# Attention output epilogue for the second sequence of each chunk: moving its scaling and residual add from the vector engine to the scalar engine and GpSimd

A Trainium2 kernel in raw Bass, reviewed for correctness before it was run.

## The reference

~~~python
import numpy as np
import jax
import jax.numpy as jnp
def _softmax(x, axis=-1):
    return jax.nn.softmax(x, axis=axis)
def _gelu(x):
    return jax.nn.gelu(x, approximate=True)
def _silu(x):
    return jax.nn.silu(x)
def _sigmoid(x):
    return jax.nn.sigmoid(x)
def _layernorm(x, axis=-1, eps=1e-05):
    m = jnp.mean(x, axis=axis, keepdims=True)
    v = jnp.var(x, axis=axis, keepdims=True)
    return (x - m) / jnp.sqrt(v + eps)
def _scatter_add(tgt, idx, src, axis=0):
    return tgt.at[idx].add(src)
def _segment_sum(src, seg, n):
    return jax.ops.segment_sum(src, seg, n)
kernel_name = 'mk_prb_d1_jaxref_r8_69f707'
def setup_inputs(seed: int=0):
    np.random.seed(seed)
    _w = jnp.asarray
    def _L0_attn_setup():
        import jax, jax.numpy as jnp
        import numpy as np
        B, S, D = (8, 256, 128)
        EPS = 1e-07
        def _loc_weights(steps):
            idx = jnp.arange(steps)
            location = jnp.abs(idx[None, :] - idx[:, None]).astype(jnp.float32)
            lw = 1.0 / (location + EPS) * (location != 0).astype(jnp.float32)
            return lw
        key = jax.random.key(seed)
        kx, kw = jax.random.split(key)
        x = jax.random.normal(kx, (B, S, D), dtype=jnp.float32)
        limit = float(np.sqrt(6.0 / (D + D)))
        W = jax.random.uniform(kw, (D, D), dtype=jnp.float32, minval=-limit, maxval=limit)
        b = jnp.zeros((D,), dtype=jnp.float32)
        return {'x': x, 'W': W, 'b': b}
    _L0_attn_in = _L0_attn_setup()
    def _L0_ffn_setup():
        import jax, jax.numpy as jnp
        import numpy as np
        BS, SLEN, DIM = (1, 256, 128)
        NUM_EXPERTS, TOP_K = (8, 2)
        HID = 176
        def _masked_grouped_mm(x, w, onehot):
            g = jnp.einsum('tk,gnk->tgn', x, w, preferred_element_type=jnp.float32)
            return jnp.einsum('tgn,tg->tn', g, onehot)
        def moe_forward(x, gate_w, expert_bias, w_up, w_down, shared_w_up, shared_w_down):
            bs, slen, dim = x.shape
            xf = x.reshape(-1, dim)
            scores = jax.nn.sigmoid((xf @ gate_w.T).astype(jnp.float32))
            biased = scores + expert_bias
            _, sel = jax.lax.top_k(biased, TOP_K)
            top_scores = jnp.take_along_axis(scores, sel, axis=-1)
            flat_sel = sel.reshape(-1)
            counts = jnp.bincount(flat_sel, length=NUM_EXPERTS)
            order = jnp.argsort(flat_sel, stable=True)
            scores_sorted = top_scores.reshape(-1)[order]
            token_ids = order // TOP_K
            routed_in = (xf[token_ids] * scores_sorted[:, None]).astype(x.dtype)
            seg = jnp.repeat(jnp.arange(NUM_EXPERTS), counts, total_repeat_length=flat_sel.shape[0])
            onehot = jax.nn.one_hot(seg, NUM_EXPERTS, dtype=jnp.float32)
            h = _masked_grouped_mm(routed_in.astype(jnp.bfloat16), w_up.astype(jnp.bfloat16), onehot)
            h = jnp.square(jax.nn.relu(h.astype(jnp.bfloat16)))
            routed_out = _masked_grouped_mm(h.astype(jnp.bfloat16), w_down.astype(jnp.bfloat16), onehot)
            routed_out = routed_out.astype(jnp.bfloat16).astype(x.dtype)
            hs = jnp.square(jax.nn.relu(xf @ shared_w_up.T))
            shared_out = hs @ shared_w_down.T
            combined = jnp.zeros((flat_sel.shape[0], dim), routed_out.dtype).at[order].set(routed_out)
            out = combined.reshape(-1, TOP_K, dim).sum(axis=1) + shared_out
            return out.reshape(bs, slen, dim)
        key = jax.random.key(seed)
        k = jax.random.split(key, 6)
        s = 0.02
        return {'x': jax.random.normal(k[0], (BS, SLEN, DIM), jnp.float32), 'gate_w': jax.random.normal(k[1], (NUM_EXPERTS, DIM), jnp.float32) * s, 'expert_bias': jnp.zeros((NUM_EXPERTS,), jnp.float32), 'w_up': jax.random.normal(k[2], (NUM_EXPERTS, HID, DIM), jnp.float32) * s, 'w_down': jax.random.normal(k[3], (NUM_EXPERTS, DIM, HID), jnp.float32) * s, 'shared_w_up': jax.random.normal(k[4], (HID, DIM), jnp.float32) * s, 'shared_w_down': jax.random.normal(k[5], (DIM, HID), jnp.float32) * s}
    _L0_ffn_in = _L0_ffn_setup()
    _d = {'L0_attn_x': _L0_attn_in['x'], 'L0_attn_W': _L0_attn_in['W'], 'L0_attn_b': _L0_attn_in['b'], 'L0_ffn_gate_w': _L0_ffn_in['gate_w'], 'L0_ffn_expert_bias': _L0_ffn_in['expert_bias'], 'L0_ffn_w_up': _L0_ffn_in['w_up'], 'L0_ffn_w_down': _L0_ffn_in['w_down'], 'L0_ffn_shared_w_up': _L0_ffn_in['shared_w_up'], 'L0_ffn_shared_w_down': _L0_ffn_in['shared_w_down']}
    _x0 = _d['L0_attn_x']
    _d['L0_attn_x'] = jax.random.normal(jax.random.fold_in(jax.random.key(seed), 1), (16, 256, 128), dtype=_x0.dtype)
    del _x0
    return _d
def reference(L0_attn_x, L0_attn_W, L0_attn_b, L0_ffn_gate_w, L0_ffn_expert_bias, L0_ffn_w_up, L0_ffn_w_down, L0_ffn_shared_w_up, L0_ffn_shared_w_down):
    def _L0_attn_ref(x, W, b):
        import jax, jax.numpy as jnp
        import numpy as np
        B, S, D = (8, 256, 128)
        EPS = 1e-07
        def _loc_weights(steps):
            idx = jnp.arange(steps)
            location = jnp.abs(idx[None, :] - idx[:, None]).astype(jnp.float32)
            lw = 1.0 / (location + EPS) * (location != 0).astype(jnp.float32)
            return lw
        steps = x.shape[1]
        x_tran = jnp.matmul(x, W) + b
        weights = jnp.einsum('bsd,btd->bst', x_tran, x)
        lw = _loc_weights(steps)
        weights = jnp.exp(jnp.tanh(weights * lw))
        off_diag = 1.0 - jnp.eye(steps, dtype=weights.dtype)
        weights = weights * off_diag
        weights = weights / (jnp.sum(weights, axis=-1, keepdims=True) + EPS)
        return jnp.matmul(weights, x)
    def _L0_ffn_ref(x, gate_w, expert_bias, w_up, w_down, shared_w_up, shared_w_down):
        import jax, jax.numpy as jnp
        import numpy as np
        BS, SLEN, DIM = (1, 256, 128)
        NUM_EXPERTS, TOP_K = (8, 2)
        HID = 176
        def _masked_grouped_mm(x, w, onehot):
            g = jnp.einsum('tk,gnk->tgn', x, w, preferred_element_type=jnp.float32)
            return jnp.einsum('tgn,tg->tn', g, onehot)
        def moe_forward(x, gate_w, expert_bias, w_up, w_down, shared_w_up, shared_w_down):
            bs, slen, dim = x.shape
            xf = x.reshape(-1, dim)
            scores = jax.nn.sigmoid((xf @ gate_w.T).astype(jnp.float32))
            biased = scores + expert_bias
            _, sel = jax.lax.top_k(biased, TOP_K)
            top_scores = jnp.take_along_axis(scores, sel, axis=-1)
            flat_sel = sel.reshape(-1)
            counts = jnp.bincount(flat_sel, length=NUM_EXPERTS)
            order = jnp.argsort(flat_sel, stable=True)
            scores_sorted = top_scores.reshape(-1)[order]
            token_ids = order // TOP_K
            routed_in = (xf[token_ids] * scores_sorted[:, None]).astype(x.dtype)
            seg = jnp.repeat(jnp.arange(NUM_EXPERTS), counts, total_repeat_length=flat_sel.shape[0])
            onehot = jax.nn.one_hot(seg, NUM_EXPERTS, dtype=jnp.float32)
            h = _masked_grouped_mm(routed_in.astype(jnp.bfloat16), w_up.astype(jnp.bfloat16), onehot)
            h = jnp.square(jax.nn.relu(h.astype(jnp.bfloat16)))
            routed_out = _masked_grouped_mm(h.astype(jnp.bfloat16), w_down.astype(jnp.bfloat16), onehot)
            routed_out = routed_out.astype(jnp.bfloat16).astype(x.dtype)
            hs = jnp.square(jax.nn.relu(xf @ shared_w_up.T))
            shared_out = hs @ shared_w_down.T
            combined = jnp.zeros((flat_sel.shape[0], dim), routed_out.dtype).at[order].set(routed_out)
            out = combined.reshape(-1, TOP_K, dim).sum(axis=1) + shared_out
            return out.reshape(bs, slen, dim)
        return moe_forward(x, gate_w, expert_bias, w_up, w_down, shared_w_up, shared_w_down)
    x = L0_attn_x
    xn = _layernorm(x, axis=-1)
    x = x + _L0_attn_ref(xn, L0_attn_W, L0_attn_b) + _L0_ffn_ref(xn, L0_ffn_gate_w, L0_ffn_expert_bias, L0_ffn_w_up, L0_ffn_w_down, L0_ffn_shared_w_up, L0_ffn_shared_w_down)
    return x
_drawn_inputs = setup_inputs
def setup_inputs(seed=0):
    import zlib
    import numpy as np
    out = dict(_drawn_inputs(seed))
    spreads = {'L0_attn_b': (0.0, 0.8), 'L0_ffn_expert_bias': (0.0, 0.8)}
    factors = {'L0_ffn_gate_w': 8.0,
     'L0_ffn_w_up': 8.0,
     'L0_ffn_w_down': 8.0,
     'L0_ffn_shared_w_up': 3.717,
     'L0_ffn_shared_w_down': 3.457}
    for name, (base, spread) in spreads.items():
        noise = np.random.default_rng([zlib.crc32(name.encode()), seed]).standard_normal(out[name].shape)
        drawn = base * np.exp(spread * noise) if base else spread * noise
        out[name] = jnp.asarray(drawn.astype(out[name].dtype))
    for name, factor in factors.items():
        out[name] = (out[name] * factor).astype(out[name].dtype)
    return out
~~~

## The kernel before

This version passed the check below.

Parts that the change does not touch are left out, as marked.

~~~python
from contextlib import ExitStack
import concourse.bass as bass
from concourse import mybir
ALU = mybir.AluOpType
ACT = mybir.ActivationFunctionType
F32 = mybir.dt.float32
BF16 = mybir.dt.bfloat16
U16 = mybir.dt.uint16
I32 = mybir.dt.int32
U32 = mybir.dt.uint32
P = 128
D = 128
S = 256
E = 8
HID = 176
TAIL = HID - P
NH = E * HID
KT = NH // P
Q = 2
TILES = 4
CH = TILES * P
LN_EPS = 1e-5
ATT_EPS = 1e-7
W_AT, REST_AT, B_AT, EB_AT, EARLY = 0, D, D + 64, D + 65, D + 65 + E
SUP_AT, SDOWN_AT, STAIL_AT, LATE = 0, P, P + D, P + D + D
def moe_attention_kernel(nc, x, early, late, up, down, out):
    NCH = x.shape[0]
    with ExitStack() as ctx:
        def sb(name, shape, dt=F32):
            return ctx.enter_context(nc.sbuf_tensor(name, shape, dt))
        def ps(name, shape, dt=F32):
            return ctx.enter_context(nc.psum_tensor(name, shape, dt))
        def sem(name):
            return ctx.enter_context(nc.semaphore(name))
# ... lines 35 to 54 left out
        unused = sb("unused", [P, 2])
        x_sb = sb("x_sb", [P, NCH, TILES, D])
        stats = sb("stats", [P, 2, TILES, 6])
        meanvar = sb("meanvar", [P, 2, TILES, 2])
        var_eps = sb("var_eps", [P, TILES])
        neg_mean = sb("neg_mean", [P, 2, TILES])
        rstd = sb("rstd", [P, 2, TILES])
        xn = sb("xn", [P, NCH, TILES, D + 2])
        xnT = sb("xnT", [P, 4, CH])
        xnTb = sb("xnTb", [P, 4, CH], BF16)
        planes = sb("planes", [P, 2, 2, TILES, D], U16)
        planesT = sb("planesT", [P, 2, 2, CH], U16)
        projT = sb("projT", [P, 2, CH])
        weighted = sb("weighted", [P, 2, Q, 2 * S])
        probs = sb("probs", [P, 2, Q, 2 * S])
        rowsum = sb("rowsum", [P, Q, 2])
        rownorm = sb("rownorm", [P, Q, 2])
        scaled = sb("scaled", [P, 2, 2, D])
        resid = sb("resid", [P, 2, TILES, D])
        final = sb("final", [P, NCH, TILES, D])
        gate_sign = sb("gate_sign", [P, 1])
        expneg = sb("expneg", [P, S])
        onep = sb("onep", [P, TILES, E])
        scores = sb("scores", [P, TILES, E])
        biased = sb("biased", [P, TILES, 2 * E])
        top8 = sb("top8", [P, TILES, E])
        pair = sb("pair", [P, TILES, E])
        marked = sb("marked", [P, TILES, 2 * E])
        hot = sb("hot", [P, TILES, E])
        gates = sb("gates", [P, 2, TILES, E])
        gated = sb("gated", [P, TILES, NH], BF16)
        hidden = sb("hidden", [P, TILES, NH], BF16)
        hiddenT = sb("hiddenT", [P, 2, TILES, KT, P], BF16)
        srelu = sb("srelu", [P, 2, CH])
# ... lines 89 to 120 left out
        tanh_done, exp_done, masked = sem("tanh_done"), sem("exp_done"), sem("masked")
        attn_made, attn_step, attn_taken = sem("attn_made"), sem("attn_step"), sem("attn_taken")
        attn_scaled, first_resid = sem("attn_scaled"), sem("first_resid")
        pool_squared = sem("pool_squared")
        second_scaled, second_resid = sem("second_scaled"), sem("second_resid")
        topk_step, gates_ready = sem("topk_step"), sem("gates_ready")
        h_made, h_taken, squared = sem("h_made"), sem("h_taken"), sem("squared")
# ... lines 128 to 134 left out
        sup_made, sup_taken, sup_squared = sem("sup_made"), sem("sup_taken"), sem("sup_squared")
        out_made, sdown_made, final_ready, stored = sem("out_made"), sem("sdown_made"), sem("final_ready"), sem("stored")
        WARM = 10
        HALF = NH // 2
        PARTS = ((0, 4), (4, 8), (8, KT))
        K = 2
        LOGITS = 64 + E
        BY_DMA = (2, 4, 5, 6, 7)
        MARK = 2.0 ** 127
        def wait(engine, s, value):
            if value > 0:
                engine.wait_ge(s, value)
        def exp_bank(c):
            return small[:, S:2 * S] if c else out_ps[:, CH:CH + S]
        def proj_bank(c):
            return small if c > 1 else side
        def attend_bank(c, q):
            return out_ps[:, CH:2 * CH] if c == 0 and q == 1 else side[:, :]
        LAST = NCH - 1
# ... lines 154 to 192 left out
        def _(sp):
            def load_x(c):
                sp.dma_start(x_sb[:, c, :, :].rearrange("p t d -> p (t d)"), x[c, :, :]).then_inc(x_loaded[c], 16)
            def turn(c, t):
                if c == 0 and t == TILES - 1:
# ... lines 198 to 200 left out
                if c == LAST and t == TILES - 2:
                    sp.wait_ge(third_half_squared, 1)
                wait(sp, out_made, TILES * (c - 2) + t + 1)
                sp.dma_start_transpose(hiddenT[:, c % 2, t, :, :], hidden[:, t, :]).then_inc(hT_loaded[c % 2][t], 16)
            def turn_planes(c):
                sp.wait_ge(planes_split, merges(c))
                wait(sp, xT_merged, merges(c) - 2)
                sp.dma_start_transpose(
                    planesT[:, plane_slot(c), :, :].rearrange("p h (t n) -> p (h t) n", n=P),
                    planes[:, plane_slot(c), :, :, :].rearrange("p h t d -> p (h t d)")
                ).then_inc(planes_turned[plane_slot(c)], 16)
            def store_last(h):
                sp.wait_ge(final_ready, 2 * LAST + h + 1)
                sp.dma_start(out[LAST, :, 2 * h * D:(2 * h + 2) * D],
                             final[:, LAST, 2 * h:2 * h + 2, :].rearrange("p t d -> p (t d)")).then_inc(stored, 16)
            def store_tile(t):
                sp.wait_ge(final_ready, 2 * LAST + TILES - t + 1)
                sp.dma_start(out[LAST, :, t * D:(t + 1) * D], final[:, LAST, t, :]).then_inc(stored, 16)
            def store(c):
                sp.wait_ge(final_ready, 2 * (c + 1))
                sp.dma_start(out[c, :, :], final[:, c, :, :].rearrange("p t d -> p (t d)")).then_inc(stored, 16)
            sp.dma_start(x_sb[:, 0, 0:2, :].rearrange("p t d -> p (t d)"), x[0, :, 0:2 * D]).then_inc(x_first[0], 16)
            load_x(1)
            load_x(2)
# ... lines 225 to 245 left out
        def _(pool):
# ... lines 247 to 253 left out
            def rsqrt(c):
                wait(pool, rstd_ready, c - 1)
                pool.wait_ge(stats_ready, c + 1)
                g.tensor_scalar(var_eps[:, :], meanvar[:, c % 2, :, 1], LN_EPS, 1.0, ALU.add, ALU.mult
                                ).then_inc(rstd_step, 1)
                g.tensor_scalar(neg_mean[:, c % 2, :], meanvar[:, c % 2, :, 0], -1.0, 0.0, ALU.mult, ALU.add
                                ).then_inc(rstd_step, 1)
                pool.wait_ge(rstd_step, 2 * c)
# ... lines 262 to 268 left out
            def normalize(c, at=0, to=TILES):
                pool.wait_ge(rstd_ready, c)
                for t in range(at, to):
                    g.tensor_scalar(xn[:, c, t, 0:D], x_sb[:, c, t, :], neg_mean[:, c % 2, t:t + 1],
                                    rstd[:, c % 2, t:t + 1], ALU.add, ALU.mult).then_inc(xn_ready, 1)
            def normalize_fourth():
                t = TILES - 1
                pool.wait_ge(first_rstd, 1)
                g.tensor_scalar(xn[:, 0, t, 0:D], x_sb[:, 0, t, :], meanvar[:, 0, t, 0:1],
                                rstd[:, 0, t:t + 1], ALU.subtract, ALU.mult).then_inc(fourth_xn_ready, 1)
            def make_gates(c):
                pool.wait_ge(marks_set, c + 1)
                g.tensor_scalar(hot[:, :, :], marked[:, :, 0:E], MARK, None, ALU.is_equal).then_inc(hot_step, 1)
                pool.wait_ge(hot_step, c)
                wait(pool, h_taken, TILES * (c - 1))
                g.tensor_tensor(gates[:, c % 2, :, :], hot[:, :, :], scores[:, :, :], ALU.mult).then_inc(gates_ready, 1)
            def finish_decay():
# ... lines 286 to 290 left out
            def split(c):
                pool.wait_ge(xn_ready, xns(c, TILES - 1))
                wait(pool, planes_turned[plane_slot(c)], planes_count(c) - 16)
                g.tensor_copy(planes[:, plane_slot(c), :, :, :],
                              xn[:, c, :, 0:D].bitcast(U16).rearrange("p t (d h) -> p h t d", h=2)
                              ).then_inc(planes_split, 1)
            def merge(c):
                pool.wait_ge(planes_turned[plane_slot(c)], planes_count(c))
                wait(pool, sup_made, c - 3)
                wait(pool, dots_made, Q * (c - 3))
                wait(pool, xTb_ready, c - 3)
                g.tensor_copy(xnT[:, c % 4, :].bitcast(U16).rearrange("p (n h) -> p h n", h=2),
                              planesT[:, plane_slot(c), :, :]).then_inc(xT_merged, 1)
            def narrow(c):
                if c not in BY_DMA:
                    pool.wait_ge(xT_taken, taken(c))
                else:
                    pool.wait_ge(xT_merged, merges(c))
                if c == 0:
                    pool.wait_ge(first_half_taken, 1)
                wait(pool, h_made, TILES * (c - 3))
                g.tensor_copy(xnTb[:, c % 4, :], xnT[:, c % 4, :]).then_inc(xTb_ready, 1)
            def mask(c, q):
                pool.wait_ge(exp_done, Q * c + q + 1)
                own = probs[:, c % 2, q, :].rearrange("p (n s) -> p n s", s=P)[:, 0:4:3, :]
                g.affine_select(out=own, in_=own, compare_op=ALU.not_equal, fill=0.0, base=0,
                                pattern=[[0, 2], [-1, P]], channel_multiplier=1).then_inc(masked, 1)
            def square_shared(c):
                pool.wait_ge(sup_taken, c + 1)
                wait(pool, sdown_made, c - 1)
                g.tensor_tensor(shidden[:, c % 2, :], srelu[:, c % 2, :], srelu[:, c % 2, :], ALU.mult
                                ).then_inc(sup_squared, 1)
            def add_x(c):
                pool.wait_ge(attn_scaled, c + 1)
                wait(pool, final_ready, 2 * (c - 1))
                g.tensor_tensor(resid[:, c % 2, 0:2, :], scaled[:, c % 2, :, :], x_sb[:, c, 0:2, :], ALU.add
                                ).then_inc(first_resid, 1)
            def add_second_x():
                pool.wait_ge(second_scaled, 1)
                g.tensor_tensor(resid[:, 0, 2:4, :], scaled[:, 1, :, :], x_sb[:, 0, 2:4, :], ALU.add
                                ).then_inc(second_resid, 1)
            def square_rest(c):
                pool.wait_ge(rest_taken, c + 1)
                wait(pool, sdown_made, c - 3)
                g.tensor_tensor(rest_hidden[:, c % 4, :], rest_relu[:, c % 2, :], rest_relu[:, c % 2, :], ALU.mult
                                ).then_inc(rest_squared, 1)
            def square_first_chunk_end():
                pool.wait_ge(h_taken, TILES)
                g.tensor_tensor(hidden[:, TILES - 1, :], gated[:, TILES - 1, :], gated[:, TILES - 1, :], ALU.mult
                                ).then_inc(pool_squared, 1)
            def narrow_ident():
                pool.wait_ge(ident_made, 1)
                g.tensor_copy(ident_b[:, :], ident[:, :]).then_inc(ident_narrowed, 1)
            g.memset(xn[:, :, :, D:D + 2], 1.0).then_inc(ones_set, 1)
            g.dma_start(upT[:, :], up).then_inc(up_cast, 16)
# ... lines 346 to 349 left out
            rsqrt(1)
            normalize(1, 0, 2)
            rsqrt(2)
            normalize(2, 0, 3)
            narrow(1)
            normalize(2, 3, 4)
            split(2)
            mask(0, 0)
            mask(0, 1)
            square_rest(0)
            merge(2)
            square_shared(0)
            mask(1, 0)
            make_gates(1)
            square_first_chunk_end()
            add_second_x()
            mask(1, 1)
            rsqrt(3)
            add_x(0)
            normalize(3)
            narrow(2)
            square_rest(1)
            mask(2, 0)
            make_gates(2)
            square_rest(2)
            narrow_ident()
            add_x(1)
            square_shared(1)
            mask(2, 1)
            narrow(3)
            for k in range(3, NCH + 1):
                f, c = k, k - 1
                if k + 1 < NCH:
                    rsqrt(k + 1)
                    normalize(k + 1)
                    split(k + 1)
                add_x(c)
                if f < NCH:
                    square_rest(f)
                if f < NCH:
                    make_gates(f)
                square_shared(c)
                if f < NCH:
                    mask(f, 0)
                if k + 1 < NCH:
                    merge(k + 1)
                if f < NCH:
                    mask(f, 1)
                if k + 1 < NCH:
                    narrow(k + 1)
        @block.scalar
        def _(act):
            a = nc.scalar
            act.dma_start(x_sb[:, 0, 2:4, :].rearrange("p t d -> p (t d)"), x[0, :, 2 * D:4 * D]).then_inc(x_first[1], 16)
            act.dma_start(early_sb[:, :], early).then_inc(early_loaded, 16)
            def root():
                act.wait_ge(eps_set, 1)
# ... lines 407 to 410 left out
            def take_xT(c):
                act.wait_ge(xT_made, taken(c))
                wait(act, sup_made, c - 3)
                wait(act, dots_made, Q * (c - 3))
                wait(act, xTb_ready, c - 3)
                if c == 0:
                    a.activation(xnT[:, 0, S:CH], dots_ps[:, 0:S], ACT.Copy).then_inc(xT_taken, 1)
                else:
                    a.activation(xnT[:, c % 4, :], small[:, :], ACT.Copy).then_inc(xT_taken, 1)
            def copy_decay():
                act.wait_ge(decay_turned, 1)
                a.activation(decay[:, 2 * P:3 * P], out_ps[:, 0:P], ACT.Copy).then_inc(decay_copied, 1)
            def exp_logits(c):
                act.wait_ge(rest_made, c + 1)
                if c == 0:
                    act.wait_ge(sign_set, 2)
                wait(act, expT_made, c)
                a.activation(expneg[:, :], small[:, 0:S], ACT.Exp, scale=gate_sign[:, :]).then_inc(logits_taken, 1)
            def relu_rest(c):
                act.wait_ge(rest_made, c + 1)
                wait(act, rest_squared, c - 1)
                a.activation(rest_relu[:, c % 2, :], small[:, 0:S], ACT.Relu).then_inc(rest_taken, 1)
            def take_pair(c):
                act.wait_ge(top_found, c + 1)
                if c == 0:
                    act.wait_ge(fillers_set, 2)
                wait(act, marks_set, c)
                a.activation(pair[:, :, 0:2], top8[:, :, 0:2], ACT.Copy).then_inc(pair_set, 1)
            def take_first_proj(half):
                act.wait_ge(early_loaded, 16)
                act.wait_ge(proj_made if half else first_proj_made, 1)
                cols = slice(half * S, (half + 1) * S)
                a.activation(projT[:, 0, cols], side[:, cols], ACT.Identity, bias=b_sb
                             ).then_inc(proj_taken if half else first_proj_taken, 1)
            def take_proj(c):
                act.wait_ge(proj_made, c + 1)
                wait(act, dots_made, Q * (c - 1))
                a.activation(projT[:, c % 2, :], proj_bank(c)[:, :], ACT.Identity, bias=b_sb).then_inc(proj_taken, 1)
            def take_tanh(c, q):
                act.wait_ge(dots_taken, Q * c + q + 1)
                a.activation(weighted[:, c % 2, q, :], weighted[:, c % 2, q, :], ACT.Tanh).then_inc(tanh_done, 1)
            def take_exp(c, q):
                act.wait_ge(tanh_done, Q * c + q + 1)
                wait(act, attn_made, Q * (c - 2) + q + 1)
                a.activation(probs[:, c % 2, q, :], weighted[:, c % 2, q, :], ACT.Exp).then_inc(exp_done, 1)
            def relu_shared(c):
                act.wait_ge(sup_made, c + 1)
                wait(act, sup_squared, c - 1)
                a.activation(srelu[:, c % 2, :], shared_bank(c), ACT.Relu).then_inc(sup_taken, 1)
            def scale_attention(c):
                act.wait_ge(attn_step, 2 * Q * c + 2)
                if c == 1:
                    act.wait_ge(second_resid, 1)
                wait(act, first_resid, c - 1)
                for t in range(2):
                    last = a.activation(scaled[:, c % 2, t, :], side[:, t * (D + 1):t * (D + 1) + D], ACT.Identity,
                                        scale=rownorm[:, 0, t:t + 1])
                last.then_inc(attn_scaled, 1)
            def scale_second():
                act.wait_ge(attn_step, 4)
                for t in range(2):
                    last = a.activation(scaled[:, 1, t, :], attend_bank(0, 1)[:, t * (D + 1):t * (D + 1) + D],
                                        ACT.Identity, scale=rownorm[:, 1, t:t + 1])
                last.then_inc(second_scaled, 1)
            def square_third():
                t = TILES - 2
                act.wait_ge(hT_loaded[(LAST - 1) % 2][t], hT_count(LAST - 1))
                act.wait_ge(half_taken, t + 1)
                a.activation(hidden[:, t, 0:HALF], gated[:, t, 0:HALF], ACT.Square).then_inc(third_half_squared, 1)
                act.wait_ge(h_taken, TILES * LAST + t + 1)
                a.activation(hidden[:, t, HALF:NH], gated[:, t, HALF:NH], ACT.Square).then_inc(squared, 1)
            def square_last():
                t = TILES - 1
                act.wait_ge(hT_loaded[(LAST - 1) % 2][t], hT_count(LAST - 1))
                act.wait_ge(half_taken, TILES)
                a.activation(hidden[:, t, 0:HALF], gated[:, t, 0:HALF], ACT.Square).then_inc(half_squared, 1)
                act.wait_ge(h_taken, TILES * NCH)
# ... lines 488 to 508 left out
            take_tanh(0, 0)
            take_exp(0, 0)
            relu_rest(1)
            exp_logits(1)
            take_proj(1)
            take_tanh(0, 1)
            square(0, 0)
            take_exp(0, 1)
            take_tanh(1, 0)
            square(0, 1)
            relu_shared(0)
            take_pair(1)
            take_exp(1, 0)
            scale_attention(0)
            square(0, 2)
            scale_second()
            relu_rest(2)
            exp_logits(2)
            take_tanh(1, 1)
            take_exp(1, 1)
            scale_attention(1)
            square(1, 0)
            take_proj(2)
            square(1, 1)
            take_pair(2)
            take_tanh(2, 0)
            take_exp(2, 0)
            square(1, 2)
            relu_shared(1)
            take_xT(3)
            take_tanh(2, 1)
            square(1, 3)
            take_exp(2, 1)
            for k in range(3, NCH):
                f, c = k, k - 1
                exp_logits(f)
                relu_rest(f)
                scale_attention(c)
                square(c, 0)
                square(c, 1)
                take_proj(f)
                take_pair(f)
                relu_shared(c)
                square(c, 2)
                take_tanh(f, 0)
                take_exp(f, 0)
                square(c, 3)
                take_tanh(f, 1)
                take_exp(f, 1)
            square(LAST, 0)
            scale_attention(LAST)
            relu_shared(LAST)
            square(LAST, 1)
            square_third()
            square_last()
            take_turned(0)
            take_turned(2)
        @block.vector
        def _(dve):
# ... lines 568 to 576 left out
            def decay_distance():
# ... lines 578 to 580 left out
                dve.wait_ge(decay_step, 1)
                v.tensor_scalar(inv_dist[:, :], dist[:, :], ATT_EPS, None, ALU.add).then_inc(decay_step, 1)
                dve.wait_ge(decay_step, 2)
            def decay_inverse(at, to):
                v.reciprocal(decay[:, at:to], inv_dist[:, at:to]).then_inc(inverse_made, 1)
            def norm_stats(c):
                order = (2, 3, 0, 1) if c == 0 else range(TILES)
                if c > 0:
                    dve.wait_ge(x_loaded[c], 16)
                for t in order:
                    if c == 0 and t % 2 == 0:
                        dve.wait_ge(x_first[t // 2], 16)
                    v.bn_stats(stats[:, c % 2, t, :], x_sb[:, c, t, :]).then_inc(stats_step, 1)
                dve.wait_ge(stats_step, TILES * (c + 1))
                if c == 2:
# ... lines 596 to 602 left out
            def normalize_first():
# ... lines 604 to 606 left out
                for t in range(TILES - 1):
                    v.tensor_scalar(xn[:, 0, t, 0:D], x_sb[:, 0, t, :], meanvar[:, 0, t, 0:1],
                                    rstd[:, 0, t:t + 1], ALU.subtract, ALU.mult).then_inc(first_xn_ready, 1)
            def normalize_second(t):
                dve.wait_ge(rstd_ready, 1)
                v.tensor_scalar(xn[:, 1, t, 0:D], x_sb[:, 1, t, :], meanvar[:, 1, t, 0:1],
                                rstd[:, 1, t:t + 1], ALU.subtract, ALU.mult).then_inc(second_xn_ready, 1)
            def take_first_half():
# ... lines 615 to 618 left out
            def route_one(c):
                dve.wait_ge(expT_made, c + 1)
                v.tensor_scalar(onep[:, :, :].rearrange("p (h i) e -> p i h e", h=2),
                                exp_bank(c).rearrange("p (i h n) -> p i h n", i=2, h=2)[:, :, :, 0:E],
                                1.0, None, ALU.add).then_inc(expT_taken, 1)
            def route_scores(c):
                dve.wait_ge(expT_taken, c + 1)
                wait(dve, gates_ready, c)
                if c == 0:
                    dve.wait_ge(decay_copied, 1)
                v.reciprocal(scores_at(c), onep[:, :, :]).then_inc(topk_step, 1)
            def route_bias(c):
# ... lines 631 to 634 left out
                if c == 0:
                    dve.wait_ge(fillers_set, 2)
                v.tensor_tensor(biased[:, :, 0:E], scores_at(c), bias, ALU.add).then_inc(topk_step, 1)
            def route_top(c):
                then(c, 2)
                wait(dve, pair_set, c)
                for t in range(TILES):
                    last = v.max(top8[:, t, :], biased[:, t, 0:E])
                last.then_inc(top_found, 1)
            def route_mark(c):
                dve.wait_ge(pair_set, c + 1)
                wait(dve, hot_step, c - 1)
                for t in range(TILES):
                    last = v.match_replace(marked[:, t, 0:E + 6], pair[:, t, :], biased[:, t, 0:E + 6], MARK)
# ... lines 649 to 653 left out
            def weigh(c, q):
# ... lines 655 to 657 left out
                dve.wait_ge(dots_made, Q * c + q + 1)
                wait(dve, exp_done, Q * (c - 2) + q + 1)
                v.tensor_tensor(weighted[:, c % 2, q, :], dots_bank(c, q), decay[:, :], ALU.mult
                                ).then_inc(dots_taken, 1)
# ... lines 662 to 673 left out
            def gate_halves(t):
                dve.wait_ge(squared, squares(LAST - 1, t))
                for half in range(2):
                    if half == 0:
                        dve.wait_ge(half_made, t + 1)
                        dve.wait_ge(gates_ready, NCH)
                    else:
                        dve.wait_ge(h_made, TILES * LAST + t + 1)
                    cols = slice(half * HALF, (half + 1) * HALF)
                    share = gates[:, LAST % 2, t, half * E // 2:(half + 1) * E // 2].rearrange(
                        "p (e a) -> p e a", a=1).to_broadcast([P, E // 2, HID])
                    v.scalar_tensor_tensor(out=gated[:, t, cols].rearrange("p (e h) -> p e h", e=E // 2),
                                           in0=h_ps[:, cols].rearrange("p (e h) -> p e h", e=E // 2), scalar=0.0,
                                           in1=share, op0=ALU.max, op1=ALU.mult
                                           ).then_inc(h_taken if half else half_taken, 1)
            def attend_sums(c, q):
                dve.wait_ge(attn_made, Q * c + q + 1)
                if q == 0:
                    wait(dve, attn_scaled, c)
                sums = attend_bank(c, q)[:, 0:2 * (D + 1)].rearrange("p (t n) -> p t n", t=2)[:, :, D]
                v.tensor_scalar(rowsum[:, q, :], sums, ATT_EPS, None, ALU.add).then_inc(attn_step, 1)
            def attend_norm(c, q):
                dve.wait_ge(attn_step, 2 * (Q * c + q) + 1)
                v.reciprocal(rownorm[:, q, :], rowsum[:, q, :]).then_inc(attn_step, 1)
            def attend(c):
                dve.wait_ge(attn_step, 2 * (Q * c + 1) + 2)
                for t in range(2):
                    last = v.scalar_tensor_tensor(
                        out=resid[:, c % 2, 2 + t, :], in0=attend_bank(c, 1)[:, t * (D + 1):t * (D + 1) + D],
                        scalar=rownorm[:, 1, t:t + 1], in1=x_sb[:, c, 2 + t, :],
                        op0=ALU.mult, op1=ALU.add)
                last.then_inc(attn_taken, 1)
            def finish(c, h):
                if h == 0:
                    if c == LAST:
                        dve.wait_ge(out_made, TILES * LAST + 2)
                    else:
                        dve.wait_ge(sdown_made, c + 1)
                    dve.wait_ge(first_resid, c + 1)
                else:
                    dve.wait_ge(out_made, TILES * (c + 1))
                    if c == 0:
                        dve.wait_ge(second_resid, 1)
                    else:
                        dve.wait_ge(attn_taken, c)
                v.tensor_tensor(final[:, c, 2 * h:2 * h + 2, :], out_bank(c, h).rearrange("p (t d) -> p t d", t=2),
                                resid[:, c % 2, 2 * h:2 * h + 2, :], ALU.add).then_inc(final_ready, 1)
            def finish_tile(t):
                dve.wait_ge(out_made, TILES * LAST + (TILES if t == 2 else TILES - 1))
                dve.wait_ge(attn_taken, LAST)
                v.tensor_tensor(final[:, LAST, t, :], out_at(LAST, t), resid[:, LAST % 2, t, :], ALU.add
                                ).then_inc(final_ready, 1)
            set_constants()
            decay_distance()
            decay_inverse(0, P)
            decay_inverse(P, P + P // 2)
            norm_stats(0)
            decay_inverse(P + P // 2, 2 * P)
            normalize_first()
            take_first_half()
            norm_stats(1)
            norm_stats(2)
            route_one(0)
            route_scores(0)
            normalize_second(2)
# ... lines 739 to 759 left out
            attend_norm(0, 1)
            gate(1, 0)
            attend_sums(1, 0)
            attend_norm(1, 0)
            norm_stats(3)
            route_one(2)
            gate(1, 1)
            route_scores(2)
            route_bias(2)
            attend_sums(1, 1)
            route_top(2)
            gate(1, 2)
            weigh(2, 0)
            attend_norm(1, 1)
            route_mark(2)
            attend(1)
            finish(0, 0)
            gate(1, 3)
            finish(0, 1)
            weigh(2, 1)
            for k in range(3, NCH):
                f, c, o, g = k, k - 1, k - 2, k + 1
                gate(c, 0)
                attend_sums(c, 0)
                attend_norm(c, 0)
                if g < NCH:
                    norm_stats(g)
                gate(c, 1)
                route_one(f)
                route_scores(f)
                attend_sums(c, 1)
                route_bias(f)
                attend_norm(c, 1)
                attend(c)
                finish(o, 0)
                route_top(f)
                gate(c, 2)
                weigh(f, 0)
                route_mark(f)
                gate(c, 3)
                finish(o, 1)
                weigh(f, 1)
            gate_halves(0)
            attend_sums(LAST, 0)
            attend_norm(LAST, 0)
            gate_halves(1)
            finish(LAST - 1, 0)
            gate_halves(2)
            finish(LAST - 1, 1)
# ... lines 809 to 816 left out
            finish(LAST, 0)
            attend(LAST)
            finish_tile(3)
            finish_tile(2)
        @block.tensor
        def _(pe):
            t_ = nc.tensor
            def transpose_x(c):
# ... lines 825 to 830 left out
                for t in range(TILES):
                    if c == 0 and t < TILES - 1:
                        pe.wait_ge(first_xn_ready, t + 1)
                    elif c == 0:
                        pe.wait_ge(fourth_xn_ready, 1)
                    else:
                        pe.wait_ge(second_xn_ready, t - 1) if c == 1 and t > 1 else pe.wait_ge(xn_ready, xns(c, t))
                    bank, at = (dots_ps, t * P - S) if c == 0 and t >= 2 else (small, t * P)
                    last = t_.transpose(bank[:, at:at + P], xn[:, c, t, 0:D], ident[:, :])
                    if c == 0 and t == 1:
# ... lines 841 to 869 left out
            def project_first(half):
                pe.wait_ge(early_loaded, 16)
                if half:
                    pe.wait_ge(xT_taken, 1)
                else:
                    pe.wait_ge(first_half_taken, 1)
                cols = slice(half * S, (half + 1) * S)
                t_.matmul(side[:, cols], W_sb, xnT[:, 0, cols], start=True, stop=True
                          ).then_inc(proj_made if half else first_proj_made, 1)
            def project(c):
                if c == 1:
# ... lines 881 to 885 left out
            def dots(c, q):
                if c == 0 and q == 0:
                    pe.wait_ge(first_proj_taken, 1)
                else:
                    pe.wait_ge(proj_taken, c + 1)
                if c == 0 and q == 1:
# ... lines 892 to 900 left out
                last.then_inc(dots_made, 1)
            def attend(c, q):
                pe.wait_ge(masked, Q * c + q + 1)
                if c == 0 and q == 0:
                    pe.wait_ge(ones_set, 1)
                if q == 0:
                    if c == 0:
                        pe.wait_ge(proj_taken, 2)
                    elif c == 1:
                        pe.wait_ge(attn_scaled, 1)
                    else:
                        pe.wait_ge(sup_taken, c)
                elif c == 0:
                    pe.wait_ge(dots_taken, 2)
                else:
                    pe.wait_ge(attn_scaled, c + 1)
                for t in range(2):
                    for k in range(2):
                        last = t_.matmul(attend_bank(c, q)[:, t * (D + 1):(t + 1) * (D + 1)],
                                         probs[:, c % 2, q, k * S + t * P:k * S + (t + 1) * P],
                                         xn[:, c, 2 * q + k, 0:D + 1], start=(k == 0), stop=(k == 1))
                last.then_inc(attn_made, 1)
            def shared_main(c):
                if c == 0:
                    pe.wait_ge(late_loaded, 16)
                    pe.wait_ge(gates_ready, 1)
                if c == LAST:
                    pe.wait_ge(proj_taken, c + 1)
                elif c > 0:
                    pe.wait_ge(attn_taken, c)
                t_.matmul(shared_bank(c), supT, xnT[:, c % 4, :], start=True, stop=True).then_inc(sup_made, 1)
            def up_tile(c, t):
                if c == 0 and t == 0:
                    pe.wait_ge(up_cast, 16)
                if t == 0:
                    pe.wait_ge(xTb_ready, c + 1)
                wait(pe, h_taken, TILES * c + t)
                for at in range(0, NH, CH):
                    to = min(at + CH, NH)
                    last = t_.matmul(h_ps[:, at:to], xnTb[:, c % 4, t * P:(t + 1) * P], upT[:, at:to],
                                     start=True, stop=True)
                last.then_inc(h_made, 1)
            def up_by_bank(t):
                if t == 0:
                    pe.wait_ge(xTb_ready, NCH)
# ... lines 946 to 957 left out
            def shared_down_rest(c):
# ... lines 959 to 961 left out
                if c == 0:
                    pe.wait_ge(second_scaled, 1)
                else:
                    pe.wait_ge(final_ready, 2 * (c - 1) if pair_second(c) else 2 * c)
                for i in range(2):
                    for h in range(2):
# ... lines 968 to 973 left out
            def shared_down_main(c):
                pe.wait_ge(sup_squared, c + 1)
                if pair_second(c):
                    pe.wait_ge(final_ready, 2 * c)
                for t in range(TILES):
                    last = t_.matmul(out_at(c, t), shidden[:, c % 2, t * P:(t + 1) * P], sdown_main,
                                     start=False, stop=(t < 2 and c < LAST), skip_group_check=True)
                last.then_inc(sdown_made, 1)
            def down_tile(c, t):
# ... lines 983 to 985 left out
                if t == 0:
                    wait(pe, final_ready, 2 * c - 1)
                pe.wait_ge(hT_loaded[c % 2][t], hT_count(c))
                for j in range(KT):
# ... lines 990 to 1105 left out
def kernel(**inputs):
# ... lines 1107 to 1113 left out
    NB = x.shape[0]
    NCH = NB // Q
# ... lines 1116 to 1133 left out
    for name, a in (("x", x_in), ("early", early), ("late", late), ("up", up), ("down", down)):
        a = _np.ascontiguousarray(a)
        arrays[f"in_{name}"] = a
        args.append(nc.dram_tensor(f"in_{name}", a.shape, _mybir.dt.from_np(a.dtype), kind="ExternalInput").ap())
    args.append(nc.dram_tensor("out_y", (NCH, P, TILES * D), _mybir.dt.float32, kind="ExternalOutput").ap())
# ... lines 1139 to 1143 left out
~~~

## The change

The change takes the second sequence's normalise-and-add-residual step off the busy vector engine for every chunk except the last. The scalar engine scales the attention sums out of PSUM into a new double-buffered `scaled_second`, and GpSimd adds `x_sb` into `resid`. This extends the path that chunk 0 already used. The last chunk keeps the fused vector `attend(LAST)`, and the semaphores `second_scaled`, `second_resid` and `attn_taken` are renumbered to match.

~~~diff
--- before.py
+++ after.py
@@ -69,8 +69,9 @@
         probs = sb("probs", [P, 2, Q, 2 * S])
         rowsum = sb("rowsum", [P, Q, 2])
         rownorm = sb("rownorm", [P, Q, 2])
         scaled = sb("scaled", [P, 2, 2, D])
+        scaled_second = sb("scaled_second", [P, 2, 2, D])
         resid = sb("resid", [P, 2, TILES, D])
         final = sb("final", [P, NCH, TILES, D])
         gate_sign = sb("gate_sign", [P, 1])
         expneg = sb("expneg", [P, S])
@@ -324,11 +325,12 @@
                 pool.wait_ge(attn_scaled, c + 1)
                 wait(pool, final_ready, 2 * (c - 1))
                 g.tensor_tensor(resid[:, c % 2, 0:2, :], scaled[:, c % 2, :, :], x_sb[:, c, 0:2, :], ALU.add
                                 ).then_inc(first_resid, 1)
-            def add_second_x():
-                pool.wait_ge(second_scaled, 1)
-                g.tensor_tensor(resid[:, 0, 2:4, :], scaled[:, 1, :, :], x_sb[:, 0, 2:4, :], ALU.add
+            def add_second_x(c):
+                pool.wait_ge(second_scaled, c + 1)
+                wait(pool, final_ready, 2 * (c - 1))
+                g.tensor_tensor(resid[:, c % 2, 2:4, :], scaled_second[:, c % 2, :, :], x_sb[:, c, 2:4, :], ALU.add
                                 ).then_inc(second_resid, 1)
             def square_rest(c):
                 pool.wait_ge(rest_taken, c + 1)
                 wait(pool, sdown_made, c - 3)
@@ -361,9 +363,9 @@
             square_shared(0)
             mask(1, 0)
             make_gates(1)
             square_first_chunk_end()
-            add_second_x()
+            add_second_x(0)
             mask(1, 1)
             rsqrt(3)
             add_x(0)
             normalize(3)
@@ -373,8 +375,9 @@
             make_gates(2)
             square_rest(2)
             narrow_ident()
             add_x(1)
+            add_second_x(1)
             square_shared(1)
             mask(2, 1)
             narrow(3)
             for k in range(3, NCH + 1):
@@ -387,8 +390,10 @@
                 if f < NCH:
                     square_rest(f)
                 if f < NCH:
                     make_gates(f)
+                if c < LAST:
+                    add_second_x(c)
                 square_shared(c)
                 if f < NCH:
                     mask(f, 0)
                 if k + 1 < NCH:
@@ -458,19 +463,19 @@
                 wait(act, sup_squared, c - 1)
                 a.activation(srelu[:, c % 2, :], shared_bank(c), ACT.Relu).then_inc(sup_taken, 1)
             def scale_attention(c):
                 act.wait_ge(attn_step, 2 * Q * c + 2)
-                if c == 1:
-                    act.wait_ge(second_resid, 1)
                 wait(act, first_resid, c - 1)
                 for t in range(2):
                     last = a.activation(scaled[:, c % 2, t, :], side[:, t * (D + 1):t * (D + 1) + D], ACT.Identity,
                                         scale=rownorm[:, 0, t:t + 1])
                 last.then_inc(attn_scaled, 1)
-            def scale_second():
-                act.wait_ge(attn_step, 4)
+            def scale_second(c):
+                act.wait_ge(attn_step, 2 * (Q * c + 1) + 2)
+                wait(act, second_resid, c - 1)
                 for t in range(2):
-                    last = a.activation(scaled[:, 1, t, :], attend_bank(0, 1)[:, t * (D + 1):t * (D + 1) + D],
+                    last = a.activation(scaled_second[:, c % 2, t, :],
+                                        attend_bank(c, 1)[:, t * (D + 1):t * (D + 1) + D],
                                         ACT.Identity, scale=rownorm[:, 1, t:t + 1])
                 last.then_inc(second_scaled, 1)
             def square_third():
                 t = TILES - 2
@@ -520,17 +525,18 @@
             take_pair(1)
             take_exp(1, 0)
             scale_attention(0)
             square(0, 2)
-            scale_second()
+            scale_second(0)
             relu_rest(2)
             exp_logits(2)
             take_tanh(1, 1)
             take_exp(1, 1)
             scale_attention(1)
             square(1, 0)
             take_proj(2)
             square(1, 1)
+            scale_second(1)
             take_pair(2)
             take_tanh(2, 0)
             take_exp(2, 0)
             square(1, 2)
@@ -545,8 +551,9 @@
                 relu_rest(f)
                 scale_attention(c)
                 square(c, 0)
                 square(c, 1)
+                scale_second(c)
                 take_proj(f)
                 take_pair(f)
                 relu_shared(c)
                 square(c, 2)
@@ -696,8 +703,9 @@
                 dve.wait_ge(attn_step, 2 * (Q * c + q) + 1)
                 v.reciprocal(rownorm[:, q, :], rowsum[:, q, :]).then_inc(attn_step, 1)
             def attend(c):
                 dve.wait_ge(attn_step, 2 * (Q * c + 1) + 2)
+                dve.wait_ge(final_ready, 2 * (c - 1))
                 for t in range(2):
                     last = v.scalar_tensor_tensor(
                         out=resid[:, c % 2, 2 + t, :], in0=attend_bank(c, 1)[:, t * (D + 1):t * (D + 1) + D],
                         scalar=rownorm[:, 1, t:t + 1], in1=x_sb[:, c, 2 + t, :],
@@ -711,17 +719,14 @@
                         dve.wait_ge(sdown_made, c + 1)
                     dve.wait_ge(first_resid, c + 1)
                 else:
                     dve.wait_ge(out_made, TILES * (c + 1))
-                    if c == 0:
-                        dve.wait_ge(second_resid, 1)
-                    else:
-                        dve.wait_ge(attn_taken, c)
+                    dve.wait_ge(second_resid, c + 1)
                 v.tensor_tensor(final[:, c, 2 * h:2 * h + 2, :], out_bank(c, h).rearrange("p (t d) -> p t d", t=2),
                                 resid[:, c % 2, 2 * h:2 * h + 2, :], ALU.add).then_inc(final_ready, 1)
             def finish_tile(t):
                 dve.wait_ge(out_made, TILES * LAST + (TILES if t == 2 else TILES - 1))
-                dve.wait_ge(attn_taken, LAST)
+                dve.wait_ge(attn_taken, 1)
                 v.tensor_tensor(final[:, LAST, t, :], out_at(LAST, t), resid[:, LAST % 2, t, :], ALU.add
                                 ).then_inc(final_ready, 1)
             set_constants()
             decay_distance()
@@ -771,9 +776,8 @@
             gate(1, 2)
             weigh(2, 0)
             attend_norm(1, 1)
             route_mark(2)
-            attend(1)
             finish(0, 0)
             gate(1, 3)
             finish(0, 1)
             weigh(2, 1)
@@ -789,9 +793,8 @@
                 route_scores(f)
                 attend_sums(c, 1)
                 route_bias(f)
                 attend_norm(c, 1)
-                attend(c)
                 finish(o, 0)
                 route_top(f)
                 gate(c, 2)
                 weigh(f, 0)
@@ -926,9 +929,9 @@
                     pe.wait_ge(gates_ready, 1)
                 if c == LAST:
                     pe.wait_ge(proj_taken, c + 1)
                 elif c > 0:
-                    pe.wait_ge(attn_taken, c)
+                    pe.wait_ge(second_scaled, c + 1)
                 t_.matmul(shared_bank(c), supT, xnT[:, c % 4, :], start=True, stop=True).then_inc(sup_made, 1)
             def up_tile(c, t):
                 if c == 0 and t == 0:
                     pe.wait_ge(up_cast, 16)
~~~

## The check

The check is the build for the chip, then a run in the instruction-level simulator with its race detector on. The run must end, and the outputs must be finite and agree with the reference within bounds. The ways it can end:

A. it passes
B. a data race: two accesses to the same memory (SBUF, PSUM or DRAM) that nothing orders, a PSUM bank conflict among them
C. a semaphore race: a wait that different increments can meet, or an increment or clear that is not ordered with a wait and can change what the wait sees
D. deadlock or hang: instructions wait on each other for ever, whether the build finds the cycle, the simulator stops, or the run times out
E. NaN or inf turns up in an output or on the way
F. wrong values: finite, but they differ from the reference by more than the check allows
G. a read of memory that was never written or still holds another tile's data, or an access out of bounds
H. the build refuses the kernel: no space, an operand or instruction that the hardware rules do not allow, or a check of the builder such as low-precision accumulation
I. the chip stops the program with an error

## The review, before the run

The shape gives NB=16, Q=2, NCH=8 and LAST=7.

**Counts.**
- `scale_second` runs for c=0, 1 and, in the loop `range(3, NCH)`, for c=2..6. `second_scaled` therefore reaches 7.
- `add_second_x` runs for 0, 1 and, under `if c < LAST`, for 2..6. `second_resid` reaches 7.
- The largest wait on either semaphore is c+1=7, in `shared_main(6)`, `add_second_x(6)` and `finish(6, 1)`.
- `attn_taken` now gets one increment, from `attend(LAST)`, and `finish_tile` waits for 1.
- No visible line still asks `attn_taken` for more than 1.
- `attn_step` gains 4 per chunk, so `2 * (Q * c + 1) + 2` = 4c+4 is exactly `attend_norm(c, 1)`. Each of these semaphores has one incrementing engine.

**`scaled_second`** (2 KiB per partition, two slots).
- ACT writes slot c%2 after `wait(act, second_resid, c - 1)`, so `add_second_x(c-2)` has read it.
- Pool reads after `second_scaled` reaches c+1.
- `scaled` no longer shares its slot 1 with chunk 0's second half, so dropping the `second_resid` wait from `scale_attention(1)` is sound.

**`resid[:, c%2, 2:4]`**.
- Pool writes after `final_ready` reaches 2(c-1), which is both halves of `finish(c-2)`.
- DVE reads after `second_resid` reaches c+1.
- `attend(LAST)` writes slot 1 after `final_ready` 12. DVE has by then passed `second_resid` 6 in `finish(5, 1)`, which orders it behind Pool's last write there.

**`rownorm[:, 1, :]`** has one slot and is now read by ACT on chunks 1..6 too.
- The next writer, `attend_norm(c+1, 1)`, follows `attend_sums(c+1, 1)`, which follows PE `attend(c+1, 1)`.
- That PE step waits for `attn_scaled` c+2. It comes from `scale_attention(c+1)`, which ACT issues after `scale_second(c)`. ACT is a strict FIFO by the Trainium skill (PSUM page), so the read is finished. Chunk 0 already relied on this chain.

**PSUM `side`**.
- ACT reads it after `attend_norm(c, 1)`. The DVE reads of `sums` are over by then, so no two engines share the bank.
- `shared_main(c)` overwrites it only after `pe.wait_ge(second_scaled, c + 1)`.
- `attend(c+1, 0)` waits for `sup_taken` for c+1 >= 2.
- GpSimd touches only SBUF operands in `add_second_x`.

**Deadlock, chunk 1.** `scale_second(1)` sits before `take_pair(2)` on ACT. DVE reaches `attend_norm(1, 1)` after `route_top(2)`, `gate(1, 2)` and `weigh(2, 0)`. These need `take_pair(1)`, `square(0, 2)` and `take_proj(2)`, all earlier on ACT. `route_mark(2)`, which needs `take_pair(2)`, comes later on DVE. The old `attend(1)` also followed `weigh(2, 0)`, so PE already issued `dots(2, 0)` before `shared_main(1)`.

**Deadlock, steady loop.** `scale_second(c)` now stands before `take_proj(f)`. It needs `attend_norm(c, 1)`, behind `gate(c, 1)`, `route_one(f)` and PE `attend(c, 1)`. The first two need `square(c-1, 1)` and `exp_logits(f)`, both earlier on ACT.

One order would close a cycle: PE issuing `dots(f, 0)`, which waits for `proj_taken` f+1, before `attend(c, 1)`. The PE program is not shown, and this is the place that deserves the least trust. The evidence is against it. `attend(c, 1)` is released by `scale_attention(c)`, two squares ahead of `take_proj(f)`. DVE wants `attend_sums(c, 1)` well before `weigh(f, 0)`.

On Pool, `add_second_x(c)` stands before `square_shared(c)`. The latter already depends on `shared_main(c)`, hence on `scale_second(c)` when 0 < c < LAST, so no new cycle forms. `finish(o, 1)` needs Pool work from the previous trip.

**Other checks.**
- `x_sb[:, c, 2:4]` is resident and ordered to Pool through the statistics chain.
- Slices of `attend_bank(c, 1)` match those DVE used.
- The arithmetic stays fp32 and only splits the fused multiply-add. Nothing is read before it is written.

Chances: A 0.88, B 0.04, C 0.01, D 0.05, E 0.003, F 0.01, G 0.003, H 0.003, I 0.001.

Forecast: A

## The result

The version passed the check.

## An earlier try

An earlier version of this change deadlocked:

~~~text
DeadlockException: Deadlock detected!
simulate(): machine quiescent with 24 timeline(s) still parked — deadlock:
  core 0 I-1103: parked on SemWait { wait: SyncWait { sync_type: semaphore, id: 165, ant_name: Some("attn_taken"), wait_mode: sem_ge_imm, wait_value: Some(1), wait_reg: None }, receive_overhead_ns: 7 }
  core 0 I-1105: parked on DeviceAcquire { device: Engine { engine: DVE, component: WAIT_STAGE }, role: OTHER, parts: DeviceParts { mask: 65535, mode: 0 } }
  core 0 I-1776: parked on DeviceAcquire { device: Engine { engine: PE, component: WAIT_STAGE }, role: OTHER, parts: DeviceParts { mask: 65535, mode: 0 } }
  core 0 I-1776: parked on SemWait { wait: SyncWait { sync_type: semaphore, id: 201, ant_name: Some("final_ready"), wait_mode: sem_ge_imm, wait_value: Some(4), wait_reg: None }, receive_overhead_ns: 29 }
  core 0 I-1777: parked on DeviceAcquire { device: Engine { engine: PE, component: WAIT_STAGE }, role: OTHER, parts: DeviceParts { mask: 65535, mode: 0 } }
  core 0 I-1778: parked on DeviceAcquire { device: Engine { engine: PE, component: WAIT_STAGE }, role: OTHER, parts: DeviceParts { mask: 65535, mode: 0 } }
[cut]
~~~

From that version to this one:

~~~diff
--- before.py
+++ after.py
@@ -714,27 +714,24 @@
             def finish(c, h):
                 if h == 0:
                     if c == LAST:
                         dve.wait_ge(out_made, TILES * LAST + 2)
                     else:
                         dve.wait_ge(sdown_made, c + 1)
                     dve.wait_ge(first_resid, c + 1)
                 else:
                     dve.wait_ge(out_made, TILES * (c + 1))
-                    if c == 0:
-                        dve.wait_ge(second_resid, 1)
-                    else:
-                        dve.wait_ge(attn_taken, c)
+                    dve.wait_ge(second_resid, c + 1)
                 v.tensor_tensor(final[:, c, 2 * h:2 * h + 2, :], out_bank(c, h).rearrange("p (t d) -> p t d", t=2),
                                 resid[:, c % 2, 2 * h:2 * h + 2, :], ALU.add).then_inc(final_ready, 1)
             def finish_tile(t):
                 dve.wait_ge(out_made, TILES * LAST + (TILES if t == 2 else TILES - 1))
-                dve.wait_ge(attn_taken, LAST)
+                dve.wait_ge(attn_taken, 1)
                 v.tensor_tensor(final[:, LAST, t, :], out_at(LAST, t), resid[:, LAST % 2, t, :], ALU.add
                                 ).then_inc(final_ready, 1)
             set_constants()
             decay_distance()
             decay_inverse(0, P)
             decay_inverse(P, P + P // 2)
             norm_stats(0)
             decay_inverse(P + P // 2, 2 * P)
             normalize_first()
~~~

## Which parts matter

Each of these was run through the same check:

- the change without its part at lines 700 to 723 (from `for t in range(2):`) of the kernel before: deadlocked ("DeadlockException: Deadlock detected! / simulate(): machine quiescent with 24 timeline(s) still parked — deadlock: /   core 0 I-1103: parked on SemWait { wait: SyncWait { sync_type: semaphore, id: 165, ant_name: Some("attn_taken"), wait_mode: sem_ge_imm, wait_value: Some(1), wait_reg: None }, receive_overhead_ns: 7 }")

## Why

The change moves work between engines, so one thing that can break is the renumbering of the semaphores that described the old place.

**Meaning of `attn_taken`.** Before the change, DVE ran `attend(c)` for every chunk from 1 to 7, and `finish(c, 1)` waited for `attn_taken` to reach c. Now only `attend(LAST)` remains, so the semaphore ends at 1.

The earlier try had already dropped the other `attend` calls but kept `dve.wait_ge(attn_taken, c)` in `finish`. The tool shows a wait for `attn_taken` value 1. In that version `finish(1, 1)` asks for 1, while `finish_tile` asks for LAST, which is 7.

In the DVE program `finish(1, 1)` stands inside the loop, in the trip with k=3, where o=1. The only remaining increment, `attend(LAST)`, stands after the loop. DVE therefore waited on an instruction later in its own stream. The PE wait for `final_ready` 4 follows, because the fourth increment is that same `finish(1, 1)`.

The run with the part at lines 700 to 723 taken out parks on the same wait. In this version `dve.wait_ge(second_resid, c + 1)` asks Pool instead. `add_second_x` runs for c = 0 to 6, and `finish(c, 1)` is called for the same seven values.

**Last chunk.** `dve.wait_ge(attn_taken, 1)` in `finish_tile` matches the single increment. Leaving LAST there would ask for 7 where only 1 ever comes. That edit alone was not run.

**PSUM `side`.** ACT now reads the second sequence's sums from it for chunks 1 to 6. `act.wait_ge(attn_step, 2 * (Q * c + 1) + 2)` is met only after `attend_norm(c, 1)`, so PE has finished and DVE has read the sums. PE then holds `shared_main(c)` back with `pe.wait_ge(second_scaled, c + 1)`. With `second_scaled, c` the matmul could overwrite sums that ACT still reads, if `shared_bank(c)` is `side` there, as the waits suggest. With the old `attn_taken, c`, PE at chunk 1 would wait for DVE's last `attend`. Neither was run.

**`scaled_second`.** It has two slots by `c % 2`. `wait(act, second_resid, c - 1)` keeps ACT off a slot until Pool has added chunk c-2. Pool reads only after `pool.wait_ge(second_scaled, c + 1)`. Because it is a buffer of its own, chunk 0 no longer borrows `scaled[:, 1]`, and `scale_attention(1)` could lose its wait.

**`rownorm[:, 1, :]`.** It still has one slot, which ACT now reads for chunks 1 to 6 as well as chunk 0. The next write, `attend_norm(c+1, 1)`, lies behind `attend_sums(c+1, 1)`. That lies behind PE's `attend(c+1, 1)`, which waits for `attn_scaled` c+2. ACT issues `scale_attention(c+1)` after `scale_second(c)`, so the read is over. Placing `scale_second(c)` behind the next `scale_attention` on ACT would have broken this chain. For c from 1 to 6 it would also close a cycle: `scale_attention(c+1)` needs PE's `attend(c+1, 0)`, which waits for `sup_taken` c+1, hence for `shared_main(c)`, which waits for `second_scaled` c+1. That order was not run.

**`resid[:, c % 2, 2:4]`.** Pool writes it after `wait(pool, final_ready, 2 * (c - 1))`, when both halves of chunk c-2 are finished. For `attend(LAST)`, `finish(5, 1)` has waited for Pool's `second_resid` 6, and the new `final_ready` wait asks for 12.

**Not settled.** The earlier try already had that `final_ready` wait in `attend`, and no run isolates it. It may be more than is needed. The PE call order and `shared_bank` are in lines left out. For these the passing run is the evidence that the new ACT position closes no cycle.

## On a chip

The Trainium skill (SBUF page) says a DVE instruction with two SBUF inputs contends with a GpSimd instruction that reads SBUF. The new `add_second_x` calls on Pool may therefore shift timing on a chip, and nothing shown measures it. The passing run supports correct ordering and values but gives no chip time.

## The review in hindsight

The forecast was right. The step that decided it was the count: "`attn_taken` now gets one increment, from `attend(LAST)`, and `finish_tile` waits for 1", followed by "No visible line still asks `attn_taken` for more than 1". The earlier try shows that the value alone is not enough. `finish(1, 1)` asked for exactly 1 and still hung, because the increment came later on the same engine. For the replacement, the review's check that `finish(c, 1)` asks `second_resid` for at most 7 covers the value, and its line that `finish(o, 1)` needs Pool work from the previous trip covers the position.

A smaller gap is the statement that `shared_main(c)` overwrites `side`. It was given as fact, although `shared_bank` is in lines left out. The old wait on `attn_taken` only suggests it.

The doubt about the PE order of `dots(f, 0)` and `attend(c, 1)` was marked as open and given a fair weight. The pass closes it for this version.

## What to carry to other kernels

When a step moves to another engine, list every wait on the semaphore the old step incremented, and recount both the final value and the code position of each remaining increment. A wait whose value the increments would add up to can still hang if the increment it needs lies later in the waiter's own instruction stream, as the earlier try did. Then check each single-slot operand of the moved step for its new reader, and follow the chain that holds back its next writer.
